# A change to a kernel

A Trainium2 kernel in raw Bass. Each change is traced through the code before it is run; then its result is given, and at the end why.

## The inputs

From the reference program:

~~~python
kernel_name = 'mk_decoder_postln_d1_seqx_r8_d5aff5'
~~~

The reference program's inputs, by name, type and shape:

~~~text
x: float32 [64, 64, 256]
ctx_2048: float32 [64, 64, 256]
mask_1xSxS2_ff0: float32 [1, 64, 64]
L0_attn_qkv: float32 [256, 768]
L0_attn_o_proj: float32 [256, 256]
L0_attn_gamma: float32 [256]
L0_attn_beta: float32 [256]
L0_xattn_Wq: float32 [256, 2048]
L0_xattn_bq: float32 [2048]
L0_xattn_Wk: float32 [256, 512]
L0_xattn_bk: float32 [512]
L0_xattn_Wv: float32 [256, 512]
L0_xattn_bv: float32 [512]
L0_xattn_Wo: float32 [2048, 256]
L0_xattn_qn_w: float32 [128]
L0_xattn_kn_w: float32 [128]
L0_ffn_gate_w: float32 [64, 256]
L0_ffn_gu_w: float32 [64, 128, 256]
L0_ffn_dp_w: float32 [64, 256, 64]
L0_ffn_sh_gate_w: float32 [64, 256]
L0_ffn_sh_up_w: float32 [64, 256]
L0_ffn_sh_down_w: float32 [256, 64]
L0_ffn_sh_gate1_w: float32 [1, 256]
~~~

## The kernel

This version passes the check below. Parts that the changes do not touch are left out, as marked.

~~~python
from collections import namedtuple
from contextlib import ExitStack
import concourse.bass as bass
from concourse import mybir
F32 = mybir.dt.float32
F32R = mybir.dt.float32r
BF16 = mybir.dt.bfloat16
I32 = mybir.dt.int32
U32 = mybir.dt.uint32
ALU = mybir.AluOpType
ACT = mybir.ActivationFunctionType
AX = mybir.AxisListType
P = 128
B, S, D = 64, 64, 256
C = D // P
N = B * S
TILES = N // P
HEADS, KV, HD = 16, 4, 128
PAIRS = HEADS // 2
QW, KW = HEADS * HD, KV * HD
# ... lines 21 to 48 left out
HI, LO = 0, 1
PASSES = ((HI, HI), (LO, HI), (HI, LO))
def decoder(nc, x, ctx, mask, qkv, o_proj, gamma, beta, wq, bq, wk, bk, wv, bv, wo, qn_w, kn_w, router, gate_up,
# ... lines 52 to 62 left out
    count = kept.enter_context(nc.sbuf_tensor("count", [P, EXPERTS], F32))
# ... lines 64 to 74 left out
    attention = {name: nc.alloc_semaphore(name) for name in ATTENTION_SIGNALS}
    attention_phase(nc, attention, x, ctx, mask, qkv, o_proj, gamma, beta, wq, bq, wk, bk, wv, bv, wo, qn_w, kn_w,
                    router, x1_d, slot_d, row_d, meta_d, place_d, first_d, bound_d, count, jump, gate_up, down, gu, dp,
                    places, rows, slot_of, weights, scattered, xrow)
    nc.clear_and_free_semaphores(list(attention.values()))
    nc.all_engine_barrier()
    expert = {name: nc.alloc_semaphore(name) for name in EXPERT_SIGNALS}
    combine = {name: nc.alloc_semaphore(name) for name in COMBINE_SIGNALS}
    expert_phase(nc, expert, combine, out, slot_d, row_d, meta_d, y_d, shared_d, place_d, first_d, bound_d, count, jump, w8, gu, dp,
                 places, rows, slot_of, weights, scattered, down)
    kept.close()
Tile = namedtuple("Tile", "n slot uses")
def wait_alone(eng, signal, count, held):
    eng.wait_ge(signal, count)
# ... lines 89 to 100 stand in the diff
qt_copied scored cross_masked cross_max cross_shifted cross_exp cross_sum cross_recip cross_probs cross_pt
cross_pt_copied cross_out ot_hi ot_lo cross_proj h2_done h2_stats h2_moments h2_var h2_rstd x2_normed x2_transposed
x2t_copied routed logits_copied top8 top_removed top_mask top_bias route_exp shared_exp route_kept route_sum
shared_plus route_recip shared_gate route_w
pool_held rows_cleared slots_cleared pages_cleared rows_numbered order_made tables_made
mid_step beyond_found beyond_moved moved
counted_up found row_found depth tables_out
token_named ranked placed counted slots_kept slots_sorted meta_stored row_stored0 row_stored1
""".split()
def attention_phase(nc, sig, x, ctx, mask, qkv, o_proj, gamma, beta, wq, bq, wk, bk, wv, bv, wo, qn_w, kn_w, router,
                    x1_d, slot_d, row_d, meta_d, place_d, first_d, bound_d, count, jump, gate_up, down, gu, dp,
                    places, rows, slot_of, weights, scattered, xrow):
    with ExitStack() as stack:
        def sb(name, shape, dt=F32):
# ... lines 115 to 123 stand in the diff
        bkv_b = sb("bkv_b", [P, 2 * KW])
        gamma_b = sb("gamma_b", [P, D])
        beta_b = sb("beta_b", [P, D])
        x_in = sb("x_in", [P, D])
# ... lines 128 to 136 stand in the diff
        k2 = sb("k2", [P, KV, HD])
        v2_new = sb("v2_new", [P, KW])
        k2s = sb("k2s", [P, KV, HD])
        with nc.sbuf_tensor("wo_stage", [P, HEADS * D], F32) as wo_stage:
            pass
        o2t = [sb(f"o2t{n}", [P, HEADS, P], F32R) for n in (HI, LO)]
        wo_w = [sb(f"wo_w{n}", [P, HEADS, D], F32R) for n in (HI, LO)]
        router_w = sb("router_w", [P, C, EXPERTS + 1])
        stage_b = sb("stage_b", [P, HEADS * D])
        mask_t = sb("mask_t", [P, S])
        causal = sb("causal", [P, P])
        identity = sb("identity", [P, P])
        minus_half = sb("minus_half", [P, HEADS])
        qn_c = sb("qn_c", [P, 1])
# ... lines 151 to 177 left out
        kv_stage = stage_b[:, 0:C * 2 * KW]
        qkv_stage = stage_b[:, C * 2 * KW:C * (2 * KW + 3 * D)]
# ... lines 180 to 191 left out
        x2t = sb("x2t", [P, C, P])
# ... lines 193 to 197 left out
        before = sb("before", [P, P], BF16)
# ... lines 199 to 216 left out
        sh_p = sb("sh_p", [P, 1])
        def bank(name, n):
            return stack.enter_context(nc.psum_tensor(name, [P, n, 512], F32))
        bank_a, bank_b, bank_c, bank_d, bank_e = bank("bank_a", 2), bank("bank_b", 1), bank("bank_c", 2), \
            bank("bank_d", 2), bank("bank_e", 1)
        bank_r = bank_e[:, 0, 0:D]
        turns = [bank_c[:, 0, :], bank_c[:, 1, :], bank_e[:, 0, :]]
        def split3(w):
            return w.rearrange("(c p) n -> p c n", p=P)
        def at(tile, stage, *which):
            if tile is not None:
                stage(tile.n, *which)
        def at_slot(tile, stage, *which):
            if tile is not None:
# ... lines 231 to 238 stand in the diff
        def pipeline(eng, step, until=TILES, ahead=None, middle=None):
            def peeled(i):
                step(*(Tile(i - k, (i - k) % 2, (i - k) // 2) if 0 <= i - k < TILES else None
                       for k in range(LAG + 1)))
            for i in range(FIRST):
                if ahead:
                    ahead(i)
                peeled(i)
            def looped(low, high):
                with eng.Fori(low // 2, high // 2) as two:
                    for j in range(2):
                        step(*(Tile(2 * two + (j - k), (j - k) % 2, two + (j - k) // 2) for k in range(LAG + 1)))
            if middle:
                looped(FIRST, MIDDLE + LAG)
# ... lines 253 to 260 left out
        def _(sp):
# ... lines 262 to 267 left out
            def load_x_residual(t):
                sp.wait_ge(sig["h1_done"], t)
# ... lines 270 to 273 left out
                sp.dma_start(x1_res[:, :], x1_d[bass.ts(t, P), :]).then_inc(sig["x1_res_loaded"], 16)
            def store_x1(t):
                sp.wait_ge(sig["x1_normed"], t + 1)
                sp.dma_start(x1_d[bass.ts(t, P), :], x1[:, :]).then_inc(sig["x1_stored"], 16)
            def store_row(tile):
                t, slot, uses = tile
                wait_alone(sp, sig["x2_normed"], t + 1, sig["sp_held"])
                wait_alone(sp, sig["token_named"], t + 1, sig["sp_held"])
                wait_alone(sp, sig["shared_gate"], t + 1, sig["sp_held"])
                sp.wait_ge(sig["slots_sorted"], t + 1)
                sp.dma_start(row_d[bass.ts(t, P), :], xrow[slot][:, :])\
                    .then_inc(sig[f"row_stored{slot}"], 16)
            def store_meta(t):
                wait_alone(sp, sig["slots_kept"], t + 1, sig["sp_held"])
# ... lines 288 to 295 stand in the diff
                own = dp[0:INNER, :].rearrange("p (g a h n) -> p g a h n", g=GROUPS, a=GROUP, h=2)
                for g in range(GROUPS):
                    for h in range(2):
                        sp.dma_start(own[:, g, :, h, :],
                                     down[g, h * INNER:(h + 1) * INNER, :].rearrange("p (a n) -> p a n", a=GROUP))\
                          .then_inc(weights["dp_in"], 16)
                sp.dma_start(dp[INNER:P, 8 * D:9 * D], down[GROUPS - 1, 0:INNER, 2 * D:3 * D])\
                  .then_inc(weights["dp_in"], 16)
            gate_up_groups = gu[:, 0:EPAIRS * 512].rearrange("p (g n) -> p g n", g=GROUPS)
            def load_gate_up(low, high):
                for g in range(low, high):
                    sp.dma_start(gate_up_groups[:, g, :], gate_up[g, :, :]).then_inc(weights["gu_in"], 16)
            def load_most_gate_up():
                sp.wait_ge(sig["q_transposed"], 2 * TILES)
# ... lines 310 to 315 left out
            def more(t):
                return t is not None and not (isinstance(t, int) and t + 1 >= TILES)
# ... lines 318 to 320 left out
            def clear(t):
                if isinstance(t, int) and t < FAR_FROM:
                    for first in range(*chunks.get(t, (0, 0)), 8):
                        sp.dma_start(regions[:, first:first + 8, :],
# ... lines 325 to 332 left out
            def step(a, b, c, d, e, f):
# ... lines 334 to 336 left out
                if c is not None and more(c.n):
                    load_ctx(c.n + 1)
                at(d, load_x1_residual)
                at(a, clear)
                at(b, store_x1)
                if c is not None and isinstance(c.n, int) and c.n == TILES - 1:
                    load_down()
                if d is not None and isinstance(d.n, int) and d.n == TILES - 1:
                    load_most_gate_up()
                if e is not None and isinstance(e.n, int) and e.n == TILES - 1:
                    load_last_gate_up()
                at_slot(e, store_row)
                at(e, store_meta)
            sp.dma_start(x_in[:, :], x[0:P, :]).then_inc(sig["x_loaded"], 16)
# ... lines 351 to 356 stand in the diff
            sp.dma_start(ctx_in[:, :, :], ctx[:, :, 0:P]).then_inc(sig["ctx_loaded"], 16)
            def ahead(i):
                if i == 1:
                    sp.dma_start(q_work[:, :].rearrange("p (c n) -> p c n", c=C), split3(wq))\
                      .then_inc(sig["wq_loaded"], 16)
                    sp.dma_start(wo_stage[:, :].rearrange("p (h n) -> p h n", h=HEADS),
                                 wo.rearrange("(h p) n -> p h n", p=P)).then_inc(sig["wo_loaded"], 16)
                    sp.wait_ge(sig["rows_cleared"], 3)
            pipeline(sp, step, TILES - 2, ahead, middle=all_pages_sent)
            def pass_tables():
                sp.wait_ge(sig["depth"], 21)
                sp.dma_start(first_d.rearrange("(p c) a -> p c a", p=P), whole_small[:, 0, :, :]).then_inc(sig["tables_out"], 16)
                sp.dma_start(bound_d.rearrange("k (p c) -> p k c", p=P), bounds[:, :, :])\
# ... lines 370 to 381 left out
        def _(pool):
# ... lines 383 to 387 left out
            nc.gpsimd.memset(p1t[:, :], 1.0).then_inc(sig["order_made"], 1)
# ... lines 389 to 394 left out
            for part in scan:
                nc.gpsimd.memset(part[:, 0:EXPERTS], 0.0).then_inc(sig["tables_made"], 1)
# ... lines 397 to 403 left out
            nc.gpsimd.affine_select(out=p1t[:, :], in_=p1t[:, :], compare_op=ALU.is_ge, fill=0.0,
                                    base=-1, pattern=[[1, P]], channel_multiplier=-1).then_inc(sig["order_made"], 1)
            pool.wait_ge(sig["order_made"], 2)
            nc.gpsimd.tensor_copy(before[:, :], p1t[:, :]).then_inc(sig["tables_made"], 1)
            nc.gpsimd.memset(identity[:, :], 0.0).then_inc(sig["identity_zeroed"], 1)
            nc.gpsimd.memset(causal[:, :], 0.0).then_inc(sig["causal_zeroed"], 1)
            pool.wait_ge(sig["identity_zeroed"], 1)
            nc.gpsimd.affine_select(out=identity[:, :], in_=identity[:, :], compare_op=ALU.not_equal, fill=1.0,
# ... lines 412 to 420 left out
            pool.wait_ge(sig["norm_loaded"], 32)
            def ahead(i):
                if i == 1:
                    pool.wait_ge(sig["wkv_hi"], 1)
                    nc.gpsimd.tensor_tensor(flat(wkv_w[LO][:, :, :]), kv_stage,
                                            flat(wkv_w[HI][:, :, :]).bitcast(F32), ALU.subtract)\
                        .then_inc(sig["wkv_lo"], 1)
# ... lines 428 to 432 left out
            def power_h1(t):
                power("h1_rstd", h1_rs[:, :], h1_ve[:, :], 1, "h1_var", t + 1)
            def power_h2(t):
                power("h2_rstd", h2_rs[:, :], h2_ve[:, :], 1, "h2_var", t + 1)
            def scale_x(t):
                pool.wait_ge(sig["x_hat"], t + 1)
                nc.gpsimd.tensor_tensor(x_g[:, :], x_hat[:, :], gamma_b[:, :], ALU.mult).then_inc(sig["x_scaled"], 1)
                pool.wait_ge(sig["x_scaled"], t + 1)
                nc.gpsimd.tensor_tensor(x_n[:, :], x_g[:, :], beta_b[:, :], ALU.add).then_inc(sig["x_normed"], 1)
# ... lines 442 to 451 left out
            def scale_keys(t):
                pool.wait_ge(sig["k_rstd"], t + 1)
                nc.gpsimd.tensor_tensor(k2s[:, :, :], k2[:, :, :], k2_rs[:, :].unsqueeze(2).to_broadcast([P, KV, HD]),
                                        ALU.mult).then_inc(sig["k_normed"], 1)
            def bias_values(t):
                if isinstance(t, int) and t == 0:
                    pool.wait_ge(sig["small_loaded"], 16 * SMALL)
                pool.wait_ge(sig["v2_copied"], t + 1)
                pool.wait_ge(sig["cross_out"], 2 * t)
                nc.gpsimd.tensor_tensor(flat(v2[:, :, :]), v2_new[:, :], bkv_b[:, KW:2 * KW], ALU.add)\
                    .then_inc(sig["v2_biased"], 1)
            def scatter(tile, k):
                t, slot, uses = tile
                if k == 0:
                    if isinstance(t, int) and t == 0:
# ... lines 467 to 503 left out
                pool.wait_ge(sig["pages_cleared"], 16 * FAR_STEPS)
            pipeline(pool, step, ahead=ahead, middle=far_pages_ready)
        @block.tensor
        def _(pe):
            def transpose_in(target, source):
                for c in range(C):
                    last = nc.tensor.transpose(target[:, c * P:(c + 1) * P], source[:, c * P:(c + 1) * P],
                                               identity[:, :])
                return last
            def product(target, left, right):
                for n, (a, b) in enumerate(PASSES):
                    for c in range(C):
                        last = nc.tensor.matmul(target, left[a][:, c, :], right(b, c), start=(n == 0 and c == 0),
                                                stop=(n == len(PASSES) - 1 and c == C - 1))
# ... lines 518 to 543 stand in the diff
                pe.wait_ge(sig["self_probs"], t + 1)
                pe.wait_ge(sig["x1_lo"], t)
# ... lines 546 to 563 stand in the diff
            def query_project(t, g):
                if isinstance(t, int) and t == 0 and g == 0:
                    pe.wait_ge(sig["wq_lo"], 1)
                if g == 0:
                    pe.wait_ge(sig["x1_lo"], t + 1)
                if g < 2:
                    pe.wait_ge(sig["cross_masked"], 2 * t)
                elif g == 2:
                    pe.wait_ge(sig["kt_copied"], t)
                    if not (isinstance(t, int) and t < 3):
                        pe.wait_ge(sig["counted"], t - 2)
                else:
                    pe.wait_ge(sig["q_biased"], 4 * t + 1)
                product(turns[g % 3], x1t, lambda b, c: wq_w[b][:, c, g * 512:(g + 1) * 512])\
                    .then_inc(sig["q_projected"], 1)
            def key_project(t):
                if isinstance(t, int) and t == 0:
                    pe.wait_ge(sig["wkv_lo"], 1)
                pe.wait_ge(sig["ctx_lo"], t + 1)
                pe.wait_ge(sig["q_biased"], 4 * t + 2)
                product(turns[1], ctxt, lambda b, c: wkv_w[b][:, c, 0:KW]).then_inc(sig["k_projected"], 1)
            def value_project(t):
                pe.wait_ge(sig["q_biased"], 4 * t + 3)
                product(turns[2], ctxt, lambda b, c: wkv_w[b][:, c, KW:2 * KW]).then_inc(sig["v2_projected"], 1)
            def query_transpose(t, n):
# ... lines 589 to 594 left out
                for h in range(half):
                    last = nc.tensor.transpose(bank_c[:, h // 4, (h % 4) * P:(h % 4 + 1) * P], q2s[:, n * half + h, :],
                                               identity[:, :])
                last.then_inc(sig["q_transposed"], 1)
            def key_transpose(t):
                pe.wait_ge(sig["k_normed"], t + 1)
                if isinstance(t, int) and t < 2:
# ... lines 602 to 604 left out
                for g in range(KV):
                    last = nc.tensor.transpose(bank_e[:, 0, g * P:(g + 1) * P], k2s[:, g, :], identity[:, :])
                last.then_inc(sig["k_transposed"], 1)
            def cross_score(t):
                pe.wait_ge(sig["kt_copied"], t + 1)
                pe.wait_ge(sig["qt_copied"], 2 * t + 2)
                for n in range(2):
                    for p in range(PAIRS):
                        last = nc.tensor.matmul(bank_c[:, n, p * S:(p + 1) * S],
                                                q2t[:, n, 2 * p:2 * p + 2, :].rearrange("p h s -> p (h s)"),
                                                k2t[:, p // 2, n * S:(n + 1) * S], start=True, stop=True)
                    last.then_inc(sig["scored"], 1)
            def cross_probs_transpose(t):
                pe.wait_ge(sig["cross_probs"], t + 1)
                pe.wait_ge(sig["h2_done"], t)
                for p in range(PAIRS):
                    last = nc.tensor.transpose(bank_d[:, p // 4, (p % 4) * P:(p % 4 + 1) * P],
                                               s2[:, p, :, :].rearrange("p a b -> p (a b)"), identity[:, :])
                last.then_inc(sig["cross_pt"], 1)
            def cross_attend(t, m):
# ... lines 625 to 629 left out
                for g in range(2 * m, 2 * m + 2):
                    for n in range(2):
                        last = nc.tensor.matmul(bank_d[:, n, (g % 2) * 256:(g % 2 + 1) * 256],
                                                v2[n * S:(n + 1) * S, g, :], p2t[n * S:(n + 1) * S, 2 * g:2 * g + 2, :],
                                                start=True, stop=True)
                last.then_inc(sig["cross_out"], 1)
            def cross_output(t):
                if isinstance(t, int) and t == 0:
                    pe.wait_ge(sig["wo_lo"], 1)
                pe.wait_ge(sig["ot_lo"], 4 * t + 4)
                for n, (a, b) in enumerate(PASSES):
                    for h in range(HEADS):
                        last = nc.tensor.matmul(bank_d[:, 0, 0:D], o2t[a][:, h, :], wo_w[b][:, h, :],
                                                start=(n == 0 and h == 0),
                                                stop=(n == len(PASSES) - 1 and h == HEADS - 1))
                last.then_inc(sig["cross_proj"], 1)
            def x2_transpose(tile):
# ... lines 647 to 649 left out
                pe.wait_ge(sig["v2_copied"], min(t + 3, TILES) if isinstance(t, int) else t + 3)
                transpose_in(bank_r, xrow[slot]).then_inc(sig["x2_transposed"], 1)
            def route_score(t):
                pe.wait_ge(sig["x2t_copied"], t + 1)
                for c in range(C):
                    last = nc.tensor.matmul(bank_r[:, 0:EXPERTS + 1], x2t[:, c, :], router_w[:, c, :],
                                            start=(c == 0), stop=(c == C - 1))
                last.then_inc(sig["routed"], 1)
            def rank(t):
                if isinstance(t, int) and t == 0:
                    pe.wait_ge(sig["tables_made"], TABLES)
                pe.wait_ge(sig["top_mask"], t + 1)
                pe.wait_ge(sig["kt_copied"], min(t + 3, TILES) if isinstance(t, int) else t + 3)
                nc.tensor.matmul(bank_r[:, 0:EXPERTS], before[:, :], chosen[:, :], start=True, stop=True)
                nc.tensor.matmul(bank_r[:, EXPERTS:2 * EXPERTS], ones[:, :], chosen[:, :], start=True, stop=True)\
                    .then_inc(sig["ranked"], 1)
            def step(a, b, c, d, e, f):
                at(c, self_attend)
                at(d, query_transpose, 0)
# ... lines 669 to 675 stand in the diff
                at(b, self_score)
                at(f, rank)
                at(e, cross_attend, 1)
                at(d, cross_score)
                at(c, x1_transpose)
                at(a, x_transpose)
                at(e, cross_output)
                at(c, query_project, 0)
                at(c, query_project, 1)
                at(c, query_project, 2)
                at(c, query_project, 3)
                at(b, self_probs_transpose)
                at(d, cross_probs_transpose)
# ... lines 689 to 695 stand in the diff
            def copy(done, target, source, start, count):
                act.wait_ge(sig[start], count)
                nc.scalar.activation(target, source, ACT.Copy).then_inc(sig[done], 1)
            def self_exp(t):
                act.wait_ge(sig["self_bias"], t + 1)
                nc.scalar.activation(p1[:, :], s1[:, :], ACT.Exp, bias=s1_bias[:, :], scale=SELF_SCALE,
                                     accum_out=p1_sum[:, :]).then_inc(sig["self_exp"], 1)
                if isinstance(t, int) and t == 0:
                    copy("wq_hi", flat(wq_w[HI][:, :, :]), q_work[:, :], "wq_loaded", 16)
            def square_queries(t, g):
                act.wait_ge(sig["q_biased"], 4 * t + g + 1)
                for h in range(4 * g, 4 * g + 4):
                    last = nc.scalar.activation(q2s[:, h, :], q2[:, h, :], ACT.Square, accum_out=q2_ss[:, h:h + 1])
                last.then_inc(sig["q_sumsq"], 1)
            def square_keys(t):
                act.wait_ge(sig["k_biased"], t + 1)
                for g in range(KV):
# ... lines 713 to 731 stand in the diff
                act.wait_ge(sig["v2_projected"], t)
                copy("ctx_hi", flat(ctxt[HI][:, :, :]), flat(ctx_in[:, :, :]), "ctx_loaded", 16 * t + 16)
            def copy_values(t):
                act.wait_ge(sig["v2_biased"], t)
                copy("v2_copied", v2_new[:, :], turns[2], "v2_projected", t + 1)
                if isinstance(t, int) and t == 0:
                    copy("wo_hi", flat(wo_w[HI][:, :, :]), wo_stage[:, :], "wo_loaded", 16)
            def copy_cross_probs(t):
                copy("cross_pt_copied", flat(p2t[:, :, :]), flat(bank_d[:, :, :]), "cross_pt", t + 1)
            def copy_x2(t):
                act.wait_ge(sig["routed"], t)
                copy("x2t_copied", flat(x2t[:, :, :]), bank_r, "x2_transposed", t + 1)
            def copy_keys(t):
                if isinstance(t, int) and t == 0:
                    act.wait_ge(sig["key_scale"], 1)
                act.wait_ge(sig["k_transposed"], t + 1)
                nc.scalar.activation(flat(k2t[:, :, :]), bank_e[:, 0, :], ACT.Copy, scale=key_scale[:, :])\
                    .then_inc(sig["kt_copied"], 1)
            def copy_queries(t, n):
                copy("qt_copied", q2t[:, :, n * half:(n + 1) * half, :].rearrange("p b h s -> p h b s"),
                     flat(bank_c[:, :, :]).rearrange("p (h b s) -> p h b s", b=2, s=S), "q_transposed", 2 * t + n + 1)
            def cross_exp(t):
                act.wait_ge(sig["cross_shifted"], t + 1)
                rows = s2[:, :, :, :].rearrange("p a b c -> p (a b c)")
                nc.scalar.activation(rows, rows, ACT.Exp).then_inc(sig["cross_exp"], 1)
            def cross_out_high(t, m):
                if isinstance(t, int) and t == 0 and m == 0:
                    act.wait_ge(sig["wo_lo"], 1)
                for n in range(2):
                    copy("ot_hi", o2t[HI][:, m * half:(m + 1) * half, n * S:(n + 1) * S],
                         bank_d[:, n, :].rearrange("p (h s) -> p h s", s=S), "cross_out", 2 * t + m + 1)
            def route_exp(t):
                act.wait_ge(sig["top_bias"], t + 1)
                nc.scalar.activation(rexp[:, :], logits[:, 0:EXPERTS], ACT.Exp, bias=top_neg[:, :])\
                    .then_inc(sig["route_exp"], 1)
# ... lines 767 to 776 stand in the diff
                at(c, x1_high)
                at(b, self_exp)
                at(a, x_high)
                at(d, cross_exp)
                at(c, ctx_high)
                at(c, square_queries, 0)
                at(c, square_queries, 1)
                at(b, copy_self_probs)
                at(d, copy_cross_probs)
                at(c, square_queries, 2)
                at(c, square_queries, 3)
                at(c, copy_values)
                at(c, square_keys)
# ... lines 790 to 805 stand in the diff
            def low(done, target, source, high, ready, count):
                dve.wait_ge(sig[ready], count)
                nc.vector.tensor_tensor(target, source, high.bitcast(F32), ALU.subtract).then_inc(sig[done], 1)
            def moments(source, stat, mv, ve, name, n1):
                nc.vector.bn_stats(stat[:, :], source[:, :]).then_inc(sig[name + "_stats"], 1)
                wait_alone(dve, sig[name + "_stats"], n1, sig["dve_held"])
                nc.vector.bn_aggr(mv[:, :], stat[:, :]).then_inc(sig[name + "_moments"], 1)
                dve.wait_ge(sig[name + "_moments"], n1)
                nc.vector.tensor_scalar_add(ve[:, :], mv[:, 1:2], LN_EPS).then_inc(sig[name + "_var"], 1)
            def normalise(done, target, source, mv, rs, name, n1):
                dve.wait_ge(sig[name + "_rstd"], n1)
                nc.vector.tensor_scalar(target, source[:, :], mv[:, 0:1], rs[:, :], ALU.subtract, ALU.mult)\
                    .then_inc(sig[done], 1)
            def x_moments(t):
                dve.wait_ge(sig["x_loaded"], 16 * t + 16)
                moments(x_in, x_stat, x_mv, x_ve, "x", t + 1)
# ... lines 822 to 828 stand in the diff
                dve.wait_ge(sig["self_scored"], t + 1)
                nc.vector.tensor_tensor(s1[:, :], bank_a[:, 1, 0:P], causal[:, :], ALU.add)\
                    .then_inc(sig["self_masked"], 1)
                dve.wait_ge(sig["self_masked"], t + 1)
                nc.vector.reduce_max(s1_max[:, :], s1[:, :], AX.X).then_inc(sig["self_max"], 1)
                dve.wait_ge(sig["self_max"], t + 1)
                nc.vector.tensor_scalar_mul(s1_bias[:, :], s1_max[:, :], -SELF_SCALE).then_inc(sig["self_bias"], 1)
            def self_normalise(t):
                dve.wait_ge(sig["self_exp"], t + 1)
                nc.vector.reciprocal(p1_rec[:, :], p1_sum[:, :]).then_inc(sig["self_recip"], 1)
                dve.wait_ge(sig["self_recip"], t + 1)
                nc.vector.tensor_scalar_mul(p1n[:, :], p1[:, :], p1_rec[:, :]).then_inc(sig["self_probs"], 1)
                if isinstance(t, int) and t == 0:
                    low("wq_lo", flat(wq_w[LO][:, :, :]), q_work[:, :], flat(wq_w[HI][:, :, :]), "wq_hi", 1)
            def x1_add(t):
                dve.wait_ge(sig["self_proj"], t + 1)
                dve.wait_ge(sig["x_res_loaded"], 16 * t + 16)
                nc.vector.scalar_tensor_tensor(h1[:, :], x_res[:, :], 2.0, bank_b[:, 0, 0:D], ALU.mult, ALU.add)\
                    .then_inc(sig["h1_done"], 1)
                dve.wait_ge(sig["h1_done"], t + 1)
# ... lines 849 to 852 left out
            def x1_low(t):
                low("x1_lo", flat(x1t[LO][:, :, :]), bank_b[:, 0, 0:D], flat(x1t[HI][:, :, :]), "x1_hi", t + 1)
            def ctx_low(t):
                low("ctx_lo", flat(ctxt[LO][:, :, :]), flat(ctx_in[:, :, :]), flat(ctxt[HI][:, :, :]), "ctx_hi", t + 1)
            def bias_keys(t):
                dve.wait_ge(sig["k_projected"], t + 1)
                nc.vector.tensor_tensor(flat(k2[:, :, :]), turns[1], bkv_b[:, 0:KW], ALU.add)\
# ... lines 860 to 864 left out
            def key_square(t):
                mean_square(k2_ss[:, :], k2_ve[:, :], "k", t + 1)
                if isinstance(t, int) and t == 0:
                    low("wo_lo", flat(wo_w[LO][:, :, :]), wo_stage[:, :], flat(wo_w[HI][:, :, :]), "wo_hi", 1)
# ... lines 869 to 880 left out
            def cross_mask(t, n):
                dve.wait_ge(sig["scored"], 2 * t + n + 1)
                nc.vector.tensor_tensor(s2[:, :, n, :], bank_c[:, n, :].rearrange("p (a e) -> p a e", e=S),
# ... lines 884 to 902 left out
            def cross_out_low(t, m):
                for n in range(2):
                    low("ot_lo", o2t[LO][:, m * half:(m + 1) * half, n * S:(n + 1) * S],
                        bank_d[:, n, :].rearrange("p (h s) -> p h s", s=S),
                        o2t[HI][:, m * half:(m + 1) * half, n * S:(n + 1) * S], "ot_hi", 4 * t + 2 * m + n + 1)
            def x2_add(t):
                dve.wait_ge(sig["cross_proj"], t + 1)
                dve.wait_ge(sig["x1_res_loaded"], 16 * t + 16)
                nc.vector.tensor_tensor(h2[:, :], x1_res[:, :], bank_d[:, 0, 0:D], ALU.add).then_inc(sig["h2_done"], 1)
                dve.wait_ge(sig["h2_done"], t + 1)
                moments(h2, h2_stat, h2_mv, h2_ve, "h2", t + 1)
            def x2_norm(tile):
                t, slot, uses = tile
                if isinstance(t, int) and t < 2:
# ... lines 917 to 984 left out
            def place(tile):
                t, slot, uses = tile
                n1 = t + 1
                if isinstance(t, int) and t == 0:
# ... lines 989 to 1015 left out
            expert, pair, group, by_pair, by_group, earlier, n_to, n_before, depth, jump_to, jump_before, jumped, moved, held, \
                far, over, back, skipped, row, start, short, first, base_row, scaled = (small[:, n, :] for n in range(24))
# ... lines 1018 to 1042 left out
            def table_find(c):
# ... lines 1044 to 1053 left out
                for n, (out, bound, values) in enumerate(((earlier, cum, tiles), (n_before, cum, counts), (n_to, opened, counts),
# ... lines 1055 to 1092 left out
            def table_starts():
# ... lines 1094 to 1103 left out
                nc.vector.tensor_scalar(first, row, 0.0, None, ALU.max).then_inc(sig["depth"], 1)
                dve.wait_ge(sig["depth"], 18)
                nc.vector.scalar_tensor_tensor(bounds[:, 2, :], depth, float(P), first, ALU.mult,
                                               ALU.subtract).then_inc(sig["depth"], 1)
                nc.vector.tensor_tensor(rowi[:, :, 0], first, base_row, ALU.add).then_inc(sig["depth"], 1)
                nc.vector.tensor_tensor(bounds[:, 0, :], first, base_row, ALU.add).then_inc(sig["depth"], 1)
# ... lines 1110 to 1143 left out
            def ahead(i):
                if i == 0:
                    dve.wait_ge(sig["causal_made"], 1)
                elif i == 2:
                    dve.wait_ge(sig["small_loaded"], 16 * SMALL)
# ... lines 1149 to 1177 left out
def expert_phase(nc, sig, end, out, slot_d, row_d, meta_d, y_d, shared_d, place_d, first_d, bound_d, count, jump, w8, gu, dp,
                 places, rows, slot_of, weights, scattered, down):
    with ExitStack() as stack:
        def sb(name, shape, dt=F32):
            return stack.enter_context(nc.sbuf_tensor(name, shape, dt))
# ... lines 1183 to 1198 left out
        identity = sb("identity3", [P, P])
        x_in = [sb(f"x_rows{n}", [P, 2, XW]) for n in range(8)]
        xt = [sb(f"x_turned{n}", [P, 2, C, P]) for n in range(2)]
# ... lines 1202 to 1206 left out
        part = sb("part", [P, 1])
# ... lines 1208 to 1228 left out
        META_STEPS, META_TILES = (4, 16, 60, 88), TILES // 4
        steps_of = {step: s for s, step in enumerate(order)}
# ... lines 1231 to 1251 left out
        def _(sp):
# ... lines 1253 to 1296 left out
            for s in range(STEPS):
# ... lines 1298 to 1301 left out
                if s in META_STEPS:
                    t = META_STEPS.index(s) * META_TILES
                    rows_of = slice(t * P, (t + META_TILES) * P)
                    home = t % (2 * META_TILES)
                    if t >= 2 * META_TILES:
                        sp.wait_ge(sig["w_summed"], t - META_TILES)
                    sp.dma_start(metas[:, home:home + META_TILES, :], meta_d[rows_of, :].rearrange("(t p) e -> p t e", p=P))\
# ... lines 1309 to 1331 left out
        def _(pool):
            nc.gpsimd.memset(identity[:, :], 0.0).then_inc(sig["identity_zeroed3"], 1)
            pool.wait_ge(sig["identity_zeroed3"], 1)
            nc.gpsimd.affine_select(out=identity[:, :], in_=identity[:, :], compare_op=ALU.not_equal, fill=1.0,
# ... lines 1336 to 1340 left out
            fill(part[:, :], [[0, 1]], 0, 1)
# ... lines 1342 to 1366 left out
        def _(pe):
# ... lines 1368 to 1377 left out
            def turn_x(s):
# ... lines 1379 to 1381 left out
                for j in range(2):
                    for c in range(C):
                        mm = nc.tensor.transpose(bank_x[:, s % 2, (2 * j + c) * P:(2 * j + c + 1) * P],
                                                 x_in[s % 8][:, j, c * P:(c + 1) * P], identity[:, :])
                mm.then_inc(sig["x_turned"], 1)
            def gate_and_up(s):
# ... lines 1388 to 1396 left out
                for j in range(2):
                    first = held[s][2 * j] if sparse(s) else shared_at[0]
                    for c in range(C):
                        w = gu[:, bass.ds(first + c * P, 512)].rearrange("p (w x) -> p w x", w=2)[:, :, 0:INNER]
                        mm = nc.tensor.matmul(bank_g[:, s % 2, j * P:(j + 1) * P], xt[s % 2][:, j, c, :], w,
                                              start=(c == 0), stop=(c == C - 1))
                mm.then_inc(sig["gate_up_done"], 1)
            def turn_inner(s):
# ... lines 1405 to 1407 left out
                nc.tensor.transpose(bank_i[:, s % 2, 0:P], inter[s % 2][:, :, :].rearrange("p j x -> p (j x)"),
                                    identity[:, :]).then_inc(sig["inner_turned"], 1)
# ... lines 1410 to 1431 left out
            def gather(t):
# ... lines 1433 to 1439 left out
                nc.tensor.matmul(sums, identity[:, :], shared, start=True, stop=False)
                for n in range(BY_PE):
                    pe.wait_ge(end["weighed"], BY_PE * t + n + 1)
                    mm = nc.tensor.matmul(sums, identity[:, :], weighed[t % 3][:, n, :], start=False,
# ... lines 1444 to 1494 left out
        def _(dve):
            def table_slots():
                dve.wait_ge(sig["numbered"], 2)
                dve.wait_ge(weights["tables_in"], 48)
                nc.vector.tensor_scalar(slot_of[:, 0, :], slot_of[:, 0, :], part[:, :], None, ALU.add)\
                    .then_inc(sig["slots_numbered"], 1)
                nc.vector.tensor_scalar(slot_of[:, 1, :], slot_of[:, 1, :], part[:, :], None, ALU.is_le)\
                    .then_inc(sig["slots_open"], 1)
                nc.vector.tensor_scalar(slot_of[:, 2, :], slot_of[:, 2, :], part[:, :], None, ALU.is_gt)\
# ... lines 1504 to 1544 left out
            def copy_y(s):
# ... lines 1546 to 1552 left out
                home = shared_kept[:, 2 * number(s):2 * number(s) + 2, :] if stays(s) else y[s % 4]
                for j in range(2):
                    last = nc.vector.scalar_tensor_tensor(home[:, j, :], bank_y[:, j, 0:D],
                                                          x_in[s % 8][:, j, GATE:GATE + 1], x_in[s % 8][:, j, 0:D],
                                                          ALU.mult, ALU.add)
                last.then_inc(sig["y_copied"], 1)
# ... lines 1559 to 1636 left out
def kernel(**inputs):
# ... lines 1638 to 1646 left out
    gu = gu.reshape(GROUPS, GROUP, 2, 2, INNER, C, P).transpose(0, 6, 1, 3, 5, 2, 4)
# ... lines 1648 to 1654 left out
    arrays = {
        "x": of("x").reshape(N, D), "ctx": of("ctx_2048").reshape(N, C, P).transpose(2, 1, 0),
        "mask": of("mask_1xSxS2_ff0").reshape(S, S),
        "qkv": of("L0_attn_qkv"), "o_proj": of("L0_attn_o_proj"), "gamma": of("L0_attn_gamma"),
# ... lines 1659 to 1671 left out
~~~

## The check

Each version is built for the chip and then run in the instruction-level simulator with its race detector on. The run must end, and the outputs must be finite and agree with the reference within bounds. A version can fail by a data race, a semaphore race, a deadlock, NaN or inf, wrong values, a read of memory that it has not written, or a refusal by the build. The simulator fills memory that was never written with NaN and refuses most reads of bytes that still belong to an earlier tile.

## Change 1, to the kernel above

~~~diff
--- before.py
+++ after.py
@@ -89,12 +89,12 @@
     eng.sem_inc(held)
 ATTENTION_SIGNALS = """
 dve_held sp_held
-norm_loaded qkv_loaded wkv_loaded wq_loaded wo_loaded small_loaded
-qkv_hi qkv_lo wkv_hi wkv_lo wq_hi wq_lo wo_hi wo_lo
+norm_loaded qkv_loaded o_loaded wkv_loaded wq_loaded wo_loaded small_loaded
+w_turned w_copied gh_made gh_hi gh_lo wkv_hi wkv_lo wq_hi wq_lo wo_hi wo_lo
 key_scale_a key_scale constants identity_zeroed identity_made causal_zeroed causal_half causal_made
 x_loaded x_res_loaded x1_res_loaded x1_stored x_stats x_moments x_var x_rstd x_hat x_scaled x_normed xn_transposed
-xn_hi xn_lo qk_projected v_projected qk_copied v_copied qk_transposed qkt_copied self_scored self_masked self_max
-self_bias self_exp self_recip self_probs self_pt self_pt_copied self_out self_ot self_proj h1_done h1_stats h1_moments h1_var
+xn_hi xn_lo xn_kept uw_projected uw_copied u_transposed ut_copied self_scored self_masked self_max
+self_bias self_exp self_recip self_probs self_pt self_pt_copied self_proj h1_done h1_stats h1_moments h1_var
 h1_rstd x1_normed x1_transposed x1_hi x1_lo
 ctx_loaded ctx_hi ctx_lo k_projected v2_projected k_biased v2_copied v2_biased k_sumsq k_var k_rstd
 k_normed k_transposed kt_copied q_projected q_biased q_sumsq q_var q_rstd q_normed_a q_normed_b q_transposed
@@ -115,9 +115,13 @@
             return stack.enter_context(nc.sbuf_tensor(name, shape, dt))
         wq_w = [sb(f"wq_w{n}", [P, C, QW], F32R) for n in (HI, LO)]
         wkv_w = [sb(f"wkv_w{n}", [P, C, 2 * KW], F32R) for n in (HI, LO)]
-        qkv_w = [sb(f"qkv_w{n}", [P, C, 3 * D], F32R) for n in (HI, LO)]
-        x_g, x_n, v = (sb(name, [P, D]) for name in ("x_g", "x_n", "v"))
-        qk = sb("qk", [P, 2 * D])
+        gh_w = [sb(f"gh_w{n}", [P, C, 2 * D], F32R) for n in (HI, LO)]
+        xn_t = sb("xn_t", [P, C, P])
+        ut = sb("ut", [P, C, P])
+        sb("projection_home_rest", [P, 2 * D])
+        x_g, x_n = (sb(name, [P, D]) for name in ("x_g", "x_n"))
+        sb("value_home", [P, D])
+        uw = sb("uw", [P, 2 * D])
         o_w = sb("o_w", [P, C, D])
         q_work = sb("q_work", [P, 2 * QW])
         bq_b = sb("bq_b", [P, QW])
@@ -128,9 +132,9 @@
         x_res = sb("x_res", [P, D])
         x_hat = sb("x_hat", [P, D])
         xnt = [sb(f"xnt{n}", [P, C, P], F32R) for n in (HI, LO)]
-        qkt = sb("qkt", [P, 2 * C, P])
+        sb("turned_home", [P, 2 * C, P])
         s1, p1, p1n, p1t = (sb(name, [P, P]) for name in ("s1", "p1", "p1n", "p1t"))
-        o1t = sb("o1t", [P, C, P])
+        sb("turned_output_home", [P, C, P])
         x1t = [sb(f"x1t{n}", [P, C, P], F32R) for n in (HI, LO)]
         ctx_in = sb("ctx_in", [P, C, P])
         ctxt = [sb(f"ctxt{n}", [P, C, P], F32R) for n in (HI, LO)]
@@ -231,8 +235,9 @@
                 stage(tile, *which)
         def flat(a):
             return a.rearrange("p a b -> p (a b)")
+        turned_weights = flat(k2[:, :, :]), flat(k2s[:, :, :]), v2_new[:, :]
         half = HEADS // 2
-        SMALL = 9
+        SMALL = 8
         LAG = 5
         FIRST = LAG + 1
         TABLES = 8
@@ -288,8 +293,8 @@
                 sp.wait_ge(sig["route_w"], t + 1)
                 sp.dma_start(meta_d[bass.ts(t, P), :], meta[:, :]).then_inc(sig["meta_stored"], 16)
             def load_down():
-                sp.wait_ge(sig["qk_projected"], TILES)
-                sp.wait_ge(sig["v_projected"], TILES)
+                sp.wait_ge(sig["uw_projected"], TILES)
+                sp.wait_ge(sig["self_proj"], TILES)
                 sp.wait_ge(sig["q_projected"], 4 * TILES)
                 sp.wait_ge(sig["k_projected"], TILES)
                 sp.wait_ge(sig["v2_projected"], TILES)
@@ -351,6 +356,7 @@
             for part, source in ((gamma_b, gamma), (beta_b, beta)):
                 sp.dma_start(part[:, :], source.partition_broadcast(P)).then_inc(sig["norm_loaded"], 16)
             sp.dma_start(qkv_stage.rearrange("p (c n) -> p c n", c=C), split3(qkv)).then_inc(sig["qkv_loaded"], 16)
+            sp.dma_start(o_w[:, :, :], split3(o_proj)).then_inc(sig["o_loaded"], 16)
             kv_parts = kv_stage.rearrange("p (c n) -> p c n", c=C)
             sp.dma_start(kv_parts[:, :, 0:KW], split3(wk)).then_inc(sig["wkv_loaded"], 16)
             sp.dma_start(kv_parts[:, :, KW:2 * KW], split3(wv)).then_inc(sig["wkv_loaded"], 16)
@@ -518,26 +524,21 @@
                 return last
             def x_transpose(t):
                 pe.wait_ge(sig["x_normed"], t + 1)
-                pe.wait_ge(sig["qkt_copied"], t)
+                pe.wait_ge(sig["ut_copied"], t)
                 transpose_in(bank_a[:, 0, :], x_n).then_inc(sig["xn_transposed"], 1)
             def self_project(t):
                 if isinstance(t, int) and t == 0:
-                    pe.wait_ge(sig["qkv_lo"], 1)
+                    pe.wait_ge(sig["gh_lo"], 1)
                 pe.wait_ge(sig["xn_lo"], t + 1)
-                product(bank_a[:, 1, :], xnt, lambda b, c: qkv_w[b][:, c, 0:2 * D]).then_inc(sig["qk_projected"], 1)
-                product(bank_a[:, 0, 0:D], xnt, lambda b, c: qkv_w[b][:, c, 2 * D:3 * D])\
-                    .then_inc(sig["v_projected"], 1)
+                product(bank_a[:, 1, :], xnt, lambda b, c: gh_w[b][:, c, :]).then_inc(sig["uw_projected"], 1)
             def self_transpose(t):
-                pe.wait_ge(sig["qk_copied"], t + 1)
-                pe.wait_ge(sig["v_copied"], t + 1)
-                for c in range(2 * C):
-                    last = nc.tensor.transpose(bank_a[:, 0, c * P:(c + 1) * P], qk[:, c * P:(c + 1) * P],
-                                               identity[:, :])
-                last.then_inc(sig["qk_transposed"], 1)
+                pe.wait_ge(sig["uw_copied"], t + 1)
+                pe.wait_ge(sig["xn_kept"], t + 1)
+                transpose_in(bank_a[:, 0, :], uw).then_inc(sig["u_transposed"], 1)
             def self_score(t):
-                pe.wait_ge(sig["qkt_copied"], t + 1)
+                pe.wait_ge(sig["ut_copied"], t + 1)
                 for c in range(C):
-                    last = nc.tensor.matmul(bank_a[:, 1, 0:P], qkt[:, c, :], qkt[:, C + c, :], start=(c == 0),
+                    last = nc.tensor.matmul(bank_a[:, 1, 0:P], ut[:, c, :], xn_t[:, c, :], start=(c == 0),
                                             stop=(c == C - 1))
                 last.then_inc(sig["self_scored"], 1)
             def self_probs_transpose(t):
@@ -546,18 +547,8 @@
                 nc.tensor.transpose(bank_b[:, 0, 0:P], p1n[:, :], identity[:, :]).then_inc(sig["self_pt"], 1)
             def self_attend(t):
                 pe.wait_ge(sig["self_pt_copied"], t + 1)
-                for c in range(C):
-                    last = nc.tensor.matmul(bank_b[:, 0, c * P:(c + 1) * P], v[:, c * P:(c + 1) * P], p1t[:, :],
-                                            start=True, stop=True)
-                last.then_inc(sig["self_out"], 1)
-            def self_output(t):
-                if isinstance(t, int) and t == 0:
-                    pe.wait_ge(sig["small_loaded"], 16 * SMALL)
-                pe.wait_ge(sig["self_ot"], t + 1)
-                for c in range(C):
-                    last = nc.tensor.matmul(bank_b[:, 0, 0:D], o1t[:, c, :], o_w[:, c, :], start=(c == 0),
-                                            stop=(c == C - 1))
-                last.then_inc(sig["self_proj"], 1)
+                nc.tensor.matmul(bank_b[:, 0, 0:D], p1t[:, :], uw[:, D:2 * D], start=True, stop=True)\
+                    .then_inc(sig["self_proj"], 1)
             def x1_transpose(t):
                 pe.wait_ge(sig["x1_normed"], t + 1)
                 transpose_in(bank_b[:, 0, :], x1).then_inc(sig["x1_transposed"], 1)
@@ -669,7 +660,6 @@
                 at_slot(f, x2_transpose)
                 at(b, self_project)
                 at(f, route_score)
-                at(c, self_output)
                 at(b, self_transpose)
                 at(d, key_transpose)
                 at(d, query_transpose, 1)
@@ -689,7 +679,27 @@
                 at(c, key_project)
                 at(c, value_project)
                 at(d, cross_attend, 0)
+            def weight_products():
+                parts = qkv_stage.rearrange("p (c n) -> p c n", c=C)
+                homes = bank_d[:, 0, :], bank_d[:, 1, :], bank_b[:, 0, :]
+                pe.wait_ge(sig["qkv_loaded"], 16)
+                for n, home in enumerate(homes):
+                    for j in range(C):
+                        for c in range(C):
+                            last = nc.tensor.transpose(home[:, j * D + c * P:j * D + (c + 1) * P],
+                                                       parts[:, c, n * D + j * P:n * D + (j + 1) * P], identity[:, :])
+                    last.then_inc(sig["w_turned"], 1)
+                turned = [part.rearrange("p (j d) -> p j d", j=C) for part in turned_weights]
+                pe.wait_ge(sig["w_copied"], 3)
+                pe.wait_ge(sig["o_loaded"], 16)
+                for c in range(C):
+                    for first, left, right in ((0, turned[0], turned[1]), (D, turned[2], o_w)):
+                        for j in range(C):
+                            last = nc.tensor.matmul(bank_c[:, c, first:first + D], left[:, j, c * P:(c + 1) * P],
+                                                    right[:, j, :], start=(j == 0), stop=(j == C - 1))
+                last.then_inc(sig["gh_made"], 1)
             pe.wait_ge(sig["identity_made"], 1)
+            weight_products()
             pipeline(pe, step)
         @block.scalar
         def _(act):
@@ -713,19 +723,16 @@
                     last = nc.scalar.activation(k2s[:, g, :], k2[:, g, :], ACT.Square, accum_out=k2_ss[:, g:g + 1])
                 last.then_inc(sig["k_sumsq"], 1)
             def x_high(t):
+                copy("xn_kept", flat(xn_t[:, :, :]), bank_a[:, 0, 0:D], "xn_transposed", t + 1)
                 copy("xn_hi", flat(xnt[HI][:, :, :]), bank_a[:, 0, 0:D], "xn_transposed", t + 1)
                 if isinstance(t, int) and t == 0:
                     copy("wkv_hi", flat(wkv_w[HI][:, :, :]), kv_stage, "wkv_loaded", 32)
-            def copy_qk(t):
-                copy("qk_copied", qk[:, :], bank_a[:, 1, :], "qk_projected", t + 1)
-            def copy_v(t):
-                copy("v_copied", v[:, :], bank_a[:, 0, 0:D], "v_projected", t + 1)
-            def copy_qkt(t):
-                copy("qkt_copied", flat(qkt[:, :, :]), bank_a[:, 0, :], "qk_transposed", t + 1)
+            def copy_uw(t):
+                copy("uw_copied", uw[:, :], bank_a[:, 1, :], "uw_projected", t + 1)
+            def copy_ut(t):
+                copy("ut_copied", flat(ut[:, :, :]), bank_a[:, 0, 0:D], "u_transposed", t + 1)
             def copy_self_probs(t):
                 copy("self_pt_copied", p1t[:, :], bank_b[:, 0, 0:P], "self_pt", t + 1)
-            def copy_self_out(t):
-                copy("self_ot", flat(o1t[:, :, :]), bank_b[:, 0, 0:D], "self_out", t + 1)
             def x1_high(t):
                 copy("x1_hi", flat(x1t[HI][:, :, :]), bank_b[:, 0, 0:D], "x1_transposed", t + 1)
             def ctx_high(t):
@@ -767,10 +774,9 @@
                 nc.scalar.activation(sh_e[:, :], logits[:, EXPERTS:EXPERTS + 1], ACT.Exp, scale=-1.0)\
                     .then_inc(sig["shared_exp"], 1)
             def step(a, b, c, d, e, f):
-                at(b, copy_qk)
-                at(b, copy_v)
+                at(b, copy_uw)
                 at(f, route_exp)
-                at(b, copy_qkt)
+                at(b, copy_ut)
                 at(d, copy_keys)
                 at(d, copy_queries, 1)
                 at(e, cross_out_high, 1)
@@ -790,16 +796,16 @@
                 at(d, cross_out_high, 0)
                 at(e, copy_x2)
                 at(c, copy_queries, 0)
-                at(b, copy_self_out)
-            copy("qkv_hi", flat(qkv_w[HI][:, :, :]), qkv_stage, "qkv_loaded", 16)
             for part, source in ((bq_b[:, :], bq), (bkv_b[:, 0:KW], bk), (bkv_b[:, KW:2 * KW], bv)):
                 act.dma_start(part, source.partition_broadcast(P)).then_inc(sig["small_loaded"], 16)
             for n in range(2):
                 act.dma_start(mask_t[n * S:(n + 1) * S, :], mask).then_inc(sig["small_loaded"], 16)
             act.dma_start(qn_c[:, :], qn_w.rearrange("(p a) -> p a", a=1)).then_inc(sig["small_loaded"], 16)
             act.dma_start(kn_c[:, :], kn_w.rearrange("(p a) -> p a", a=1)).then_inc(sig["small_loaded"], 16)
-            act.dma_start(o_w[:, :, :], split3(o_proj)).then_inc(sig["small_loaded"], 16)
             act.dma_start(router_w[:, :, :], split3(router)).then_inc(sig["small_loaded"], 16)
+            for n, (home, source) in enumerate(zip(turned_weights, (bank_d[:, 0, :], bank_d[:, 1, :], bank_b[:, 0, :]))):
+                copy("w_copied", home, source, "w_turned", n + 1)
+            copy("gh_hi", flat(gh_w[HI][:, :, :]), flat(bank_c[:, :, :]), "gh_made", 1)
             pipeline(act, step)
         @block.vector
         def _(dve):
@@ -822,7 +828,7 @@
             def x_norm(t):
                 normalise("x_hat", x_hat[:, :], x_in, x_mv, x_rs, "x", t + 1)
                 if isinstance(t, int) and t == 0:
-                    low("qkv_lo", flat(qkv_w[LO][:, :, :]), qkv_stage, flat(qkv_w[HI][:, :, :]), "qkv_hi", 1)
+                    low("gh_lo", flat(gh_w[LO][:, :, :]), flat(bank_c[:, :, :]), flat(gh_w[HI][:, :, :]), "gh_hi", 1)
             def x_low(t):
                 low("xn_lo", flat(xnt[LO][:, :, :]), bank_a[:, 0, 0:D], flat(xnt[HI][:, :, :]), "xn_hi", t + 1)
             def self_mask(t):
~~~

### Trace

1. Hunks in diff order.
 - Signals: the qkv/qk/v/self_out/self_ot names go; `o_loaded`, `w_turned`, `w_copied`, `gh_made`, `gh_hi`, `gh_lo`, `xn_kept`, `uw_*`, `u_transposed`, `ut_copied` come.
 - SBUF: `qkv_w` becomes `gh_w`, `xn_t`, `ut` and a filler; `v`, `qkt`, `o1t` become fillers; `qk` becomes `uw`.
 - `turned_weights` views `k2`, `k2s`, `v2_new`; `SMALL` goes from 9 to 8.
 - `load_down` waits on `uw_projected` and `self_proj`; SP loads `o_w` under `o_loaded`.
 - PE: one projection into bank_a 1, a two-block transpose, score from `ut` and `xn_t`, one-matmul attend, `self_output` removed; `weight_products` runs first over bank_d, bank_b, bank_c.
 - ACT: `xn_kept`, `copy_uw`, `copy_ut`; startup copies `w_copied`, `gh_hi`; `o_w` load removed.
 - DVE: `gh_lo` replaces `qkv_lo`.

2. Signals. Ten names leave and eleven arrive, a net of one. Against the 256 semaphores on the core, of which some are reserved, the printed list leaves room. Every new name used in the diff is declared, and the printed unchanged code uses none of the removed ones.

3. SBUF layout. Old `qkv_w` held 2×2×768 = 3072 words per partition. New: `gh_w` 2×2×512 = 2048, `xn_t` 256, `ut` 256, filler 512, total 3072. `value_home` is 256 like `v`, `uw` 512 like `qk`, `turned_home` 512 like `qkt`, `turned_output_home` 256 like `o1t`. No later address moves, so aliases by address keep their meaning.

4. Algebra of `weight_products`. `parts[p, c, n]` is qkv[c·128+p, n]. The transpose puts column n·256+j·128+q on partition q, at j·256+c·128+p, so `turned[n][q, j, d]` = W_n[d, j·128+q]. The largest slice end is 256+128+128 = 512, one bank. The first product, left `turned[0]` and right `turned[1]`, gives sum over k of Wq[d,k]·Wk[e,k]. The second gives Wv·Wo, because `o_w[:, j, :]` holds o_proj rows j·128+q. Results sit at `bank_c[:, c, 0:256]` and `[256:512]`, matching `gh_w[:, c, :]`. Score u·xnᵀ = q·kᵀ, and p·(xn·Wv·Wo) equals the old output. No bias or norm lay between in the removed lines.

5. Does a second `start` in one bank spoil the first group? For c = 0 the group at column 0 runs j = 0, 1 and ends before the group at column 256 starts. The Trainium skill's PSUM page says first_mm clears bits, not data; the finished sum stays. Closed.

6. Startup order. PE waits `identity_made` 1, then `qkv_loaded` 16, fills three banks with `w_turned` 1, 2, 3. ACT's n-th copy waits n+1, so ACT reads bank_d 0 while PE writes bank_d 1: different banks. PE waits `w_copied` 3 and `o_loaded` 16 before reading SBUF. ACT then waits `gh_made` 1 and copies both banks of bank_c; DVE's `gh_lo` waits `gh_hi` 1. PE's `self_project(0)` waits `gh_lo` 1, so PE is ordered after both readers of bank_c before `query_project(0, 0)` rewrites it. All 512 columns of each home are written before they are read.

7. Can startup deadlock? ACT issues its loads before waiting `w_turned`. PE needs only Pool's identity, which precedes Pool's `norm_loaded` wait, and SP's preamble loads. DVE reaches `gh_lo` inside `x_norm(0)`; nothing in `weight_products` needs DVE. Pool's `wkv_hi` wait is at i = 1, and ACT raises it in `x_high(0)` at i = 0. No cycle in these lines.

8. Scratch in `k2`, `k2s`, `v2_new`: who writes next? `bias_keys(0)` waits `k_projected` 1, a PE increment after the weight products in PE order; the tensor engine page states that MATMULs complete in program order. `square_keys(0)` follows `k_biased`, and `copy_values(0)` waits `v2_projected` 1. Is `wo_stage` on top of them? It is allocated after `k2s`, and its 16 KiB covers the two 8 KiB `o2t` tiles. Closed.

9. `SMALL` = 8. ACT loads: 3 biases, 2 masks, `qn_c`, `kn_c`, `router_w` = 8, so 128 is reachable and is the full count. The removed `self_output` carried PE's own `small_loaded` wait, and `route_score` reads `router_w` with only an `x2t_copied` wait. Does anything else order it? DVE waits `small_loaded` in `ahead(2)`. DVE's `x1_low(0)` belongs to c = 0, step i = 2, after that, and PE's `query_project(0, 0)` waits `x1_lo` 1 at i = 2. `route_score(0)` is at i = 5. The order holds transitively.

10. Bank_a 0. At step i, a = i and b = i−1. `x_transpose(0)` sets `xn_transposed` 1; ACT performs `xn_kept`, then `xn_hi`; DVE's `x_low` follows `xn_hi`. ACT is strict FIFO per the skill, and an increment fires on completion, so both ACT reads precede DVE's. `self_transpose(0)` at i = 1 follows `xn_lo` 1 and `xn_kept` 1, so all three readers are done. `x_transpose(1)` waits `ut_copied` 1. For a middle tile 20 it waits 20, and for tile 31 it waits 31: one increment per tile. Closed.

11. Bank_a 1. `self_project(t)` fills all 512 columns, ACT copies them, and `self_score(t)` overwrites after `ut_copied` t+1, which follows `uw_copied` on ACT. DVE's mask read against the next projection is guarded by `xn_lo`, as the first old product into this bank was; the DVE step order deciding it is left out and not changed by the diff.

12. `xn_t`, single-buffered. ACT writes tile t+1 after `xn_transposed` t+2. PE's step prints `at(b, self_score)` before `at(a, x_transpose)`, so score t is complete by then. For t = 0: at i = 1, score 0 precedes transpose 1. `ut` t+1 needs `u_transposed` t+2, from step t+2, after score t at step t+1. Both close.

13. `uw` lives longest: written at step t+1, read by `self_attend(t)` at step t+2, where ACT also runs `copy_uw(t+1)`. Is that read overwritten? `copy_uw(t+1)` waits `uw_projected` t+2, raised by `self_project(t+1)`. PE's step starts with `at(c, self_attend)`, and `at(b, self_project)` comes later. At i = 2, attend 0 precedes projection 1, so the copy comes after the read. The writer was awaited as `uw_copied` t+1 in `self_transpose(t)`.

14. Bank_b. `self_attend` writes 0:256 after `self_pt_copied` t+1, when ACT has left the bank. `x1_add` follows `self_proj`; `x1_transpose` follows `x1_normed`. `p1t` is rewritten only after `self_pt` t+2, later in PE order than attend t. The removed ACT stage at the step's end leaves no wait behind.

15. `load_down` waits `self_proj` 32, later in PE order than `self_score(31)` and with the last ACT writes of `xn_t` and `ut` behind it. `q_projected` 128 is later still. Dropping `v_projected` uncovers nothing.

16. Operands and precision: `gh_lo` has one PSUM input. Matmuls mixing `turned` and `o_w` are both F32. `gh_w` keeps the high/low split and three passes, and the folded weights are formed in fp32, so the error stays of the old order; the unseen bounds on routing are the only doubt.

17. Forecast: no fault found. The riskiest new access is `self_attend` reading `uw[:, D:2 * D]` while the next `copy_uw` approaches; `at(c, self_attend)` ahead of `at(b, self_project)` closes it. The remaining doubt is numerical sensitivity and aliases in the lines left out. The version should pass.

Verdict before the run: it passes the check (chance of passing: 87 in 100).

### Result

The version passed the check. It also gave the right result on a Trainium2 chip.

## Why change 1 passed

A near version failed with a data race:

~~~text
PsumBankConflict: PSUM bank conflict (core 0): DVE READ(bank_a) and the earlier Activation READ(bank_a) both use PSUM bank 0, partitions 0-31, and nothing orders them: the earlier instruction is Activation instruction #14 and engine DVE is only synchronized with Activation instructions through #13.
Prior Instruction I-3056 : ACT Activation wait:S[xn_transposed]>=1 out=[dt.float32@xn_t_set:[[256, 128], [1, 256]]] in=[dt.float32@bank_a_set:[[1024, 128], [1, 256]], 0, 1, 0] func=ActivationFunctionType.Copy  update:S[xn_kept]++1
[cut]
~~~

From that version to this one:

~~~diff
--- before.py
+++ after.py
@@ -724,6 +724,6 @@
                 last.then_inc(sig["k_sumsq"], 1)
             def x_high(t):
+                copy("xn_kept", flat(xn_t[:, :, :]), bank_a[:, 0, 0:D], "xn_transposed", t + 1)
                 copy("xn_hi", flat(xnt[HI][:, :, :]), bank_a[:, 0, 0:D], "xn_transposed", t + 1)
-                copy("xn_kept", flat(xn_t[:, :, :]), bank_a[:, 0, 0:D], "xn_transposed", t + 1)
                 if isinstance(t, int) and t == 0:
                     copy("wkv_hi", flat(wkv_w[HI][:, :, :]), kv_stage, "wkv_loaded", 32)
~~~

The easiest place to break is bank 0 of `bank_a`, where the transposed `x_n` of each tile is now read three times: by ACT's `xn_kept` copy, ACT's `xn_hi` copy, and DVE's `x_low`. DVE waits only on `xn_hi`, through `low("xn_lo", ..., "xn_hi", t + 1)`. Nothing makes DVE wait on `xn_kept`.

In this version `xn_kept` is issued before `xn_hi`. ACT is strict FIFO by the Trainium skill's PSUM page, so the increment of `xn_hi` also covers the earlier `xn_kept` read.

The near version had the two lines in the other order. Its message names ACT instruction #14, the copy that updates `xn_kept`, waiting `xn_transposed` >= 1 (tile 0), and says that DVE is synchronized only through #13. Number 13 is likely the `xn_hi` copy, and the DVE read is likely `x_low(0)`; the message prints neither. Two reads then meet in one bank on partitions 0-31. The rule comes from the message and the PSUM page: two engines in one bank and quadrant collide, reads against reads included.

PE's rewrite in `self_transpose` is held separately by `pe.wait_ge(sig["xn_kept"], t + 1)`, which does nothing for DVE. The version gave the right result on a chip. No chip run of the near version is shown.

The trace in hindsight. The forecast was right. Step 10 decided it: "both ACT reads precede DVE's", resting on `xn_kept`, then `xn_hi`, and ACT's FIFO order. That is the order whose reversal the near version's message faults, though step 17 ranked the read of `uw` in `self_attend` as riskier. Step 7's "PE needs only" is too narrow: `weight_products` also waits for ACT's `w_copied` 3, as step 6 says; those copies wait only for PE's earlier `w_turned`, so its conclusion of no cycle stands. Step 11 leaned on the left-out DVE step order for bank 1 of `bank_a`, and step 16 on unseen bounds; the pass settles both for the simulator's check. Step 17's doubt about aliases in left-out lines is settled in the same way.

To carry over. When a second copy by one engine is added from a PSUM bank that another engine reads after waiting on the first copy, check that the awaited increment belongs to the last of the copies in that engine's order.
